# A change to a kernel

A Trainium2 kernel in Tile for eight cores. Each change is traced through the code before it is run; then its result is given, and at the end why.

## The inputs

From the reference program:

~~~python
kernel_name = 'mk_seq_preln_d1_jaxref_r8_5cc6df'
_drawn_inputs = setup_float32
def setup_float32(seed: int=0):
    np.random.seed(seed)
    _w = jnp.asarray
    def _L0_attn_setup():
        import jax, jax.numpy as jnp
        import numpy as np
        HEADS = 16
        DIM_HEAD = 64
        ROT_DIM = 32
        SCALE = DIM_HEAD ** (-0.5)
        def _rope(x):
            n = x.shape[2]
            inv_freq = 1.0 / 10000.0 ** (jnp.arange(0, ROT_DIM, 2, dtype=jnp.float32) / ROT_DIM)
            ang = jnp.arange(n, dtype=jnp.float32)[:, None] * inv_freq[None, :]
            cos, sin = (jnp.cos(ang), jnp.sin(ang))
            x_rot, x_pass = (x[..., :ROT_DIM], x[..., ROT_DIM:])
            x1 = x_rot[..., 0::2]
            x2 = x_rot[..., 1::2]
            y1 = x1 * cos - x2 * sin
            y2 = x2 * cos + x1 * sin
            y = jnp.stack([y1, y2], axis=-1).reshape(x_rot.shape)
            return jnp.concatenate([y, x_pass], axis=-1)
        key = jax.random.key(0)
        ks = jax.random.split(key, 5)
        b, n, d = (4, 256, 128)
        inner = HEADS * DIM_HEAD
        return {'queries': jax.random.normal(ks[0], (b, n, d), jnp.float32), 'Wq': jax.random.normal(ks[1], (d, inner), jnp.float32) * d ** (-0.5), 'Wkv': jax.random.normal(ks[2], (d, 2 * inner), jnp.float32) * d ** (-0.5), 'Wout': jax.random.normal(ks[3], (inner, d), jnp.float32) * inner ** (-0.5), 'bout': jnp.zeros((d,), jnp.float32)}
    _L0_attn_in = _L0_attn_setup()
    def _L0_ffn_setup():
        import jax, jax.numpy as jnp
        import numpy as np
        D_MODEL, D_FF, RANK = (128, 512, 32)
        B, S = (4, 512)
        key = jax.random.key(0)
        ks = jax.random.split(key, 7)
        return {'x': jax.random.normal(ks[0], (B, S, D_MODEL), dtype=jnp.float32), 'U1': jax.random.normal(ks[1], (D_MODEL, RANK), dtype=jnp.float32) * 0.02, 'V1': jax.random.normal(ks[2], (RANK, D_FF), dtype=jnp.float32) * 0.02, 'b1': jnp.zeros((D_FF,), dtype=jnp.float32), 'U2': jax.random.normal(ks[3], (D_FF, RANK), dtype=jnp.float32) * 0.02, 'V2': jax.random.normal(ks[4], (RANK, D_MODEL), dtype=jnp.float32) * 0.02, 'b2': jnp.zeros((D_MODEL,), dtype=jnp.float32)}
    _L0_ffn_in = _L0_ffn_setup()
    _d = {'L0_attn_queries': _L0_attn_in['queries'], 'L0_attn_Wq': _L0_attn_in['Wq'], 'L0_attn_Wkv': _L0_attn_in['Wkv'], 'L0_attn_Wout': _L0_attn_in['Wout'], 'L0_attn_bout': _L0_attn_in['bout'], 'L0_ffn_U1': _L0_ffn_in['U1'], 'L0_ffn_V1': _L0_ffn_in['V1'], 'L0_ffn_b1': _L0_ffn_in['b1'], 'L0_ffn_U2': _L0_ffn_in['U2'], 'L0_ffn_V2': _L0_ffn_in['V2'], 'L0_ffn_b2': _L0_ffn_in['b2']}
    _x0 = _d['L0_attn_queries']
    _d['L0_attn_queries'] = jax.random.normal(jax.random.fold_in(jax.random.key(0), 1), (4, 1024, 128), dtype=_x0.dtype)
    del _x0
    return _d
def setup_float32(seed=0):
    import zlib
    import numpy as np
    out = dict(_drawn_inputs(seed))
    spreads = {'L0_attn_bout': (0.0, 0.1), 'L0_ffn_b1': (0.0, 0.8), 'L0_ffn_b2': (0.0, 0.336)}
    factors = {'L0_ffn_U1': 8.0, 'L0_ffn_V1': 8.0, 'L0_ffn_U2': 8.0, 'L0_ffn_V2': 8.0}
    for name, (base, spread) in spreads.items():
        noise = np.random.default_rng([zlib.crc32(name.encode()), seed]).standard_normal(out[name].shape)
        drawn = base * np.exp(spread * noise) if base else spread * noise
        out[name] = jnp.asarray(drawn.astype(out[name].dtype))
    for name, factor in factors.items():
        out[name] = (out[name] * factor).astype(out[name].dtype)
    return out
def setup_inputs():
    return {k: jnp.asarray(v).astype(jnp.bfloat16) for k, v in setup_float32(0).items()}
~~~

## The kernel

This version passes the check below. Parts that the changes do not touch are left out, as marked.

~~~python
import ml_dtypes
import numpy as np
import concourse.bass as bass
from concourse import mybir
from concourse.libnrt import (
    CoreAddress,
    get_dma_mask_from_physical,
    logical_to_physical_core_id,
)
A = mybir.AluOpType
F = mybir.ActivationFunctionType
ET = mybir.EngineType
BF = mybir.dt.bfloat16
F32 = mybir.dt.float32
SCALE = 0.125
PLAN = """
S8 S9 V0.1 E8 CV0.1 P1.3 S10 E9 CP1.3 S11 A0.0 T1_1.0 A0.1 P1.2 E10 A0.2 A0.3 CP1.2 A0.4 A0.5 A0.6 E11 S12
T1_1.3 T1_1.2 A0.7 P1.1 T2_1.0 R0 E12 S13 N0 S14 CP1.1 A1.0 T3_1.0 A1.1 A1.2 E13 T2_1.3 A1.3 O0 A1.4 A1.5
T3_1.3 A1.6 A1.7 OC0 E14 S15 R1 S16 N1 V1.0 E15 A2.0 A2.1 CV1.0 A2.2 A2.3 A2.4 A2.5 A2.6 T2_1.2 E16 A2.7 O1
T2_1.1 R2 S17 OC1 S18 N2 E17 T3_1.2 V1.1 A3.0 CV1.1 S19 E18 A3.1 P2.0 A3.2 A3.3 E19 CP2.0 S20 A3.4 T1_1.1 A3.5
O2 E20 A3.6 A3.7 T3_1.1 OC2 S21 R3 S22 N3 E21 P2.3 T1_2.0 A4.0 XB CP2.3 S23 E22 S24 A4.1 O3 A4.2 E23 A4.3 OC3
A4.4 T2_2.0 A4.5 A4.6 A4.7 P2.2 R4 E24 S25 N4 T3_2.0 S26 CP2.2 A5.0 E25 A5.1 A5.2 T1_2.3 A5.3 O4 A5.4 T2_2.3
# ... lines 23 to 38 left out
ON_DVE = ((1, 3), (1, 2))
EPS = 1e-5
def input_shard_spec():
    return {"L0_attn_queries": (("core_a", "core_b"), "hbm", None)}
def _rope_tables():
    p = np.arange(128)
    d = p % 64
    inv = 1.0 / 10000.0 ** (np.arange(0, 32, 2, dtype=np.float64) / 32)
    freq = np.where(d < 32, inv[np.minimum(d // 2, 15)], 0.0)
    sign = np.where(d < 32, np.where(d % 2 == 0, -1.0, 1.0), 0.0)
    tab = np.zeros((2, 128, 4, 2, 256), np.float64)
    for hf in range(2):
        pos = np.zeros(1024)
        for slot in range(8):
            half, n = hf if slot < 4 else (1 - hf), slot % 4
            lane = np.arange(128)
            row = n // 2 * 256 + 2 * lane + n % 2
            pos[slot * 128 : slot * 128 + 128] = half * 512 + row
        ang = freq[:, None] * pos[None, :]
        tab[hf, :, :, 0] = np.cos(ang).reshape(128, 4, 256)
        tab[hf, :, :, 1] = (np.sin(ang) * sign[:, None]).reshape(128, 4, 256)
    return tab.reshape(2 * 128, 2048).astype(ml_dtypes.bfloat16)
def _route(arm, rank):
    logical = arm.logical - arm.logical % 8 + rank
    phys = logical_to_physical_core_id(logical, arm.node_id_4)
    to = CoreAddress.from_physical(phys)
    return dict(
        pid=to.pnc,
        routing_id=to.rid,
        dma_engine_mask=get_dma_mask_from_physical(arm.pa.phys, phys),
    )
def kernel(tc, ins, outs):
    nc = tc.nc
    x_d = ins["L0_attn_queries"][:].rearrange("b n d -> (b n) d")
    wq_d, wkv_d, wo_d = ins["L0_attn_Wq"], ins["L0_attn_Wkv"], ins["L0_attn_Wout"]
    out_d = outs[0][:].rearrange("b n d -> (b n) d")
    tab_d = nc.inline_tensor(_rope_tables(), name="rope_tab")
    idn_d = nc.inline_tensor(np.eye(128).astype(ml_dtypes.bfloat16), name="idn_tab")
    from contextlib import ExitStack
    with ExitStack() as st:
# ... lines 79 to 85 left out
        def T(shape, dt, name):
            return one.tile(shape, dt, name=name)
        xs = T([128, 4, 128], BF, "xs")
        tab01 = [T([128, 2, 256], BF, f"tab0{c}") for c in range(2)]
        tab = T([128, 4, 2, 256], BF, "tab")
# ... lines 91 to 109 left out
        xn = T([128, 4, 128], BF, "xn")
        xnT = T([128, 1024], BF, "xnT")
        QT = [T([128, 1024], BF, f"QT{j}") for j in range(4)]
        KT = [T([128, 1024], BF, f"KT{j}") for j in range(4)]
        V = [T([128, 8, 2, 65], BF, f"V{j}") for j in range(4)]
        o_sb = T([128, 8, 512], BF, "o_sb")
        OT = T([128, 4, 1024], BF, "OT")
        rs = T([128, 18, 4], F32, "rs")
        part = [T([128, 2, 128], F32, f"part{i}") for i in range(2)]
        recv = [T([128, 2, 128], F32, f"recv{i}") for i in range(2)]
        xb = T([128, 4, 128], F32, "xb")
        xr = T([128, 4, 128], F32, "xr")
        x2 = T([128, 4, 128], F32, "x2")
        W1 = T([128, 512], BF, "W1")
        W2 = T([128, 4, 128], BF, "W2")
        u1T = T([32, 128], BF, "u1T")
        u2T = T([32, 512], BF, "u2T")
        st2 = T([128, 4, 6], F32, "st2")
        mv2 = T([128, 4, 2], F32, "mv2")
        rstd2 = T([128, 4], F32, "rstd2")
        xn2 = T([128, 4, 128], BF, "xn2")
        xn2T = T([128, 512], BF, "xn2T")
        HT = [T([128, 4, n], BF, f"HT{n}_{c}") for c, n in enumerate((256, 128, 128))]
        land = [T([128, 8, 256 + 2 * c], BF, f"land{c}") for c in range(2)]
        xall = T([128, 8, 512], BF, "xall")
        safe = T([128, 18, 4], F32, "safe")
        safe_row, who = T([128, 1], F32, "safe_row"), T([128, 1], BF, "who")
        flag = T([1, 1], mybir.dt.int32, "flag")
        for s, eng in enumerate((nc.sync, nc.scalar)):
            eng.dma_start(
                out=xs[:, 2 * s : 2 * s + 2, :],
                in_=x_d[256 * s : 256 * s + 256, :].rearrange("(p n) d -> p n d", n=2),
            )
        nc.sync.dma_start(out=idn[:], in_=idn_d[:, :])
        nc.scalar.preload_act_table_set("natural_log_exp_and_others")
        sp_pid = nc.sync.partition_id()
        sp_hf = sp_pid % 2
        a_pid = nc.scalar.partition_id()
        a_hf = a_pid % 2
        nc.scalar.dma_start(out=wk0[:], in_=wkv_d[:, bass.ds(a_hf * 512, 128)])
        nc.sync.dma_start(out=wq0[:], in_=wq_d[:, bass.ds(sp_hf * 512, 128)])
        tab_rs = tab_d[bass.ds(sp_hf * 128, 128), :].rearrange("p (c a b) -> p c a b", c=4, a=2)
        for c in range(2):
            nc.sync.dma_start(out=tab01[c][:], in_=tab_rs[:, c, :, :])
        nc.sync.dma_start(out=tab[:], in_=tab_rs)
        nc.sync.dma_start(out=wv[:], in_=wkv_d[:, bass.ds(sp_hf * 512 + 1024, 512)])
        nc.sync.dma_start(out=wk[:], in_=wkv_d[:, bass.ds(sp_hf * 512 + 128, 384)])
        nc.sync.dma_start(out=wq[:], in_=wq_d[:, bass.ds(sp_hf * 512 + 128, 384)])
        nc.sync.dma_start(out=bo[:], in_=ins["L0_attn_bout"][:].partition_broadcast(128))
        nc.sync.dma_start(
            out=wo[:], in_=wo_d[bass.ds(sp_hf * 512, 512), :].rearrange("(j p) d -> p j d", p=128)
        )
        nc.sync.dma_start(out=u1[:], in_=ins["L0_ffn_U1"][:, :])
        nc.sync.dma_start(out=v1[:], in_=ins["L0_ffn_V1"][:, :])
        nc.sync.dma_start(out=u2[:], in_=ins["L0_ffn_U2"][:, :].rearrange("(t p) r -> p t r", p=128))
        nc.sync.dma_start(out=v2[:], in_=ins["L0_ffn_V2"][:, :])
        man = st.enter_context(
            tc.manual_schedule(engines={ET.PE, ET.Activation, ET.DVE, ET.Pool})
        )
        cc = cs.enter_context(
            tc.collective(
                replica_groups=[list(range(8))],
                shared_outs=[t[:] for t in recv + land] + [xnT[:, 512:1024], xall[:]],
                sems=8,
            )
        )
        nc.vector.memset(warm[:], 0.0)
        nc.vector.memset(eps[:], EPS)
        nc.vector.memset(ones[:], 1.0)
        nc.vector.memset(mhalf[:], -0.5)
        nc.vector.memset(b1[:], 0.0)
        nc.vector.memset(b2[:], 0.0)
        nc.sync.dma_start(out=b1[0:1, :], in_=ins["L0_ffn_b1"][:].rearrange("(a f) -> a f", a=1))
        nc.sync.dma_start(out=b2[0:1, :], in_=ins["L0_ffn_b2"][:].rearrange("(a f) -> a f", a=1))
        def m_tile(shape=(128, 512), dt=F32):
            return psM.tile(list(shape), dt, name="M")
        def b_tile(bank, shape, dt=F32):
            return psT.tile(list(shape), dt, name=f"bank{bank}", offset=2048 * bank)
        wt = b_tile(4, (128, 512))
        def keep_warm(bank, times):
            for _ in range(times):
                nc.tensor.matmul(bank, warm[:, 0:128], warm[:], start=True, stop=True)
        keep_warm(wt[:], 8)
        def ln_stats(src, stat, mvt, lo, hi):
            for n in range(lo, hi):
                nc.vector.bn_stats(stat[:, n, :], src[:, n, :])
            for n in range(lo, hi):
                nc.vector.bn_aggr(mvt[:, n, :], stat[:, n, :])
        def ln_rstd(mvt, rst, lo, hi, eng=nc.vector):
            eng.tensor_scalar(out=rst[:, lo:hi], in0=mvt[:, lo:hi, 1], scalar1=EPS, scalar2=None, op0=A.add)
            nc.gpsimd.tensor_tensor(out=rst[:, lo:hi], in0=rst[:, lo:hi], in1=mhalf[:, 0 : hi - lo], op=A.pow)
        def ln_apply(src, mvt, rst, dst, lo, hi, eng=nc.vector):
            for n in range(lo, hi):
                eng.tensor_scalar(
                    out=dst[:, n, :],
                    in0=src[:, n, :],
                    scalar1=mvt[:, n, 0:1],
                    scalar2=rst[:, n : n + 1],
                    op0=A.subtract,
                    op1=A.mult,
                )
        def transpose2(src, lo, out):
            for i in range(2):
                nc.tensor.transpose(out[:, i * 128 : i * 128 + 128], src[:, lo + i, :], idn[:])
        def cols(c, n=256):
            return slice(c * n, c * n + n)
        def proj2(w, ws, c, a, b):
            nc.tensor.matmul(a, w[:], xnT[:, cols(c)], start=True, stop=True)
            nc.tensor.matmul(b, ws[:], xnT[:, cols(c)], start=True, stop=True)
        def rope_psum(a, b, dst, c, eng=nc.vector):
            t1 = wrk.tile([128, 256], BF, name="t1")
            t2 = wrk.tile([128, 256], BF, name="t2")
            nc.vector.tensor_tensor(out=t1[:], in0=a, in1=tab[:, c, 0, :], op=A.mult)
            nc.vector.tensor_tensor(out=t2[:], in0=b, in1=tab[:, c, 1, :], op=A.mult)
            eng.tensor_tensor(out=dst[:, cols(c)], in0=t1[:], in1=t2[:], op=A.add)
        held = {}
        def qk_project(j, i):
            held["m"] = m = m_tile()
            w = (wk, wq)[i % 2]
            nc.tensor.matmul(
                m[:], w[:, (j - 1) * 128 : j * 128], xnT[:, cols(i // 2, 512)], start=True, stop=True
            )
        def qk_evacuate(j, i):
            r, sw, t1 = (wrk.tile([128, 2, 256], BF, name=n) for n in ("raw", "swp", "t1w"))
            held["qk", j, i] = r, sw, t1
            nc.vector.tensor_copy(r[:].rearrange("p a n -> p (a n)"), held["m"][:])
            rv, sv = (t[:].rearrange("(c t) a n -> t c (a n)", t=2) for t in (r, sw))
            for t in range(2):
                nc.sync.dma_start(out=sv[t], in_=rv[1 - t])
        def qk_rotate(j, i, step, eng=nc.gpsimd):
            r, sw, t1 = held["qk", j, i][:3]
            half = i // 2
            tb = tab[:, 2 * half : 2 * half + 2, :, :]
            if step == 1:
                nc.vector.tensor_tensor(out=t1[:], in0=r[:], in1=tb[:, :, 0, :], op=A.mult)
            elif step == 2:
                t2 = wrk.tile([128, 2, 256], BF, name="t2w")
                held["qk", j, i] = r, sw, t1, t2
                eng.tensor_tensor(out=t2[:], in0=sw[:], in1=tb[:, :, 1, :], op=A.mult)
            else:
                dst = (KT[j], QT[j])[i % 2][:, cols(half, 512)].rearrange("p (a n) -> p a n", a=2)
                eng.tensor_tensor(out=dst, in0=t1[:], in1=held["qk", j, i][3][:], op=A.add)
        def v_project(j, c):
            held["m"] = m = psA.tile([128, 512], F32, name="acc") if j == 0 else m_tile()
            for i in range(4):
                kt = c * 4 + i
                nc.tensor.matmul(
                    m[:, i * 128 : i * 128 + 128],
                    xnT[:, kt * 128 : kt * 128 + 128],
                    wv[:, j * 128 : j * 128 + 128],
                    start=True,
                    stop=True,
                )
        def v_evacuate(j, c):
            nc.vector.tensor_copy(
                V[j][:, 4 * c : 4 * c + 4, :, 0:64],
                held["m"][:].rearrange("p (t h d) -> p t h d", t=4, h=2),
            )
# ... lines 268 to 280 left out
        def unit(u):
            return units[u]
        def column(n, i, h):
            sub = 0
            if unit(groups[n][0][0])[2] == 1:
                i, sub = divmod(i, 2)
            return 512 * h + 256 * i + 128 * sub
        def s_tile(n):
            return psT.tile([128, 4, 256], F32, name="S", offset=4096 * ((n + 2) % 3))
        def emit_S(n, s=None):
            s = S_tiles[n] = s or s_tile(n)
            flat = s[:].rearrange("p a b -> p (a b)")
            for i, (u, kt) in enumerate(groups[n]):
                j, q0, nq = unit(u)
                for h in range(2):
                    lo = column(n, i, h)
                    nc.tensor.matmul(
                        flat[:, lo : lo + nq * 128],
                        KT[j][h * 64 : h * 64 + 64, kt * 128 : kt * 128 + 128],
                        QT[j][h * 64 : h * 64 + 64, q0 * 128 : (q0 + nq) * 128],
                        start=True,
                        stop=True,
                    )
        def emit_exp(n):
            s = S_tiles.pop(n)
            p = P_tiles[n] = ppp.tile([128, 1024], BF, name="P")
            nc.scalar.activation(p[:], s[:].rearrange("p a b -> p (a b)"), F.Exp, scale=SCALE)
        def acc_view(u):
            nq = unit(u)[2]
            return acc[u][:, 0 : 130 * nq].rearrange("p (h q d) -> p h q d", h=2, q=nq)
# ... lines 311 to 323 left out
        def emit_AV(u, kt):
            j, q0, nq = unit(u)
            if kt == 0:
                acc[u] = b_tile(0, (128, 512)) if u == 17 else psA.tile([128, 512], F32, name="acc")
# ... lines 328 to 340 left out
        def o_cols(u):
            j, q0, nq = unit(u)
            return [o_sb[:, q0 + q, j * 128 : j * 128 + 128] for q in range(nq)]
        def turn(src, m):
            for i, t in enumerate(src):
                nc.tensor.transpose(m[:, i * 128 : i * 128 + 128], t, idn[:])
        def copy_OT(m, u):
            j, q0, nq = unit(u)
            nc.vector.tensor_copy(OT[:, j, q0 * 128 : (q0 + nq) * 128], m)
        def y_matmuls(out, q, js):
            for j in js:
                nc.tensor.matmul(
                    out, OT[:, j, q * 128 : q * 128 + 128], wo[:, j, :], start=(j == 0), stop=(j == 3)
                )
        def y_evacuate(q0):
            m = held["m"]
            if q0 >= 4:
                nc.vector.tensor_copy(part[q0 // 2 - 2][:], m[:])
            else:
                nc.vector.tensor_tensor(out=x2[:, 0:2, :], in0=m[:], in1=xr[:, 0:2, :], op=A.add)
        def w12_product(i):
            if i == 0:
                m = m_tile((32, 640), BF)
                turn([u1[:]] + [u2[:, t, :] for t in range(4)], m)
            elif i == 1:
                m = m_tile()
                nc.tensor.matmul(m[:], u1T[:], v1[:], start=True, stop=True)
            else:
                m = m_tile((128, 4, 128))
                for t in range(4):
                    nc.tensor.matmul(m[:, t, :], u2T[:, t * 128 : t * 128 + 128], v2[:], start=True, stop=True)
            held["m"] = m
        def w12_evacuate(i):
            m = held["m"]
            if i == 0:
                nc.vector.tensor_copy(u1T[:], m[:, 0:128])
                nc.vector.tensor_copy(u2T[:], m[:, 128:640])
            else:
                nc.vector.tensor_copy((W1, W2)[i - 1][:], m[:])
        piece = [(0, 2), (2, 1), (3, 1)]
        def ffn_apply(i):
            lo, n = piece[i]
            ln_apply(x2, mv2, rstd2, xn2, lo, lo + n)
        def ffn_eps(i):
            lo, n = piece[i]
            nc.vector.tensor_scalar(
                out=rstd2[:, lo : lo + n], in0=mv2[:, lo : lo + n, 1], scalar1=EPS, scalar2=None, op0=A.add
            )
        def ffn_pow(i):
            lo, n = piece[i]
            sl = rstd2[:, lo : lo + n]
            nc.gpsimd.tensor_tensor(out=sl, in0=sl, in1=mhalf[:, 0:n], op=A.pow)
        def ffn_turn(i, m):
            lo, n = piece[i]
            turn([xn2[:, lo + k, :] for k in range(n)], m)
        def ffn_copy(i, m):
            lo, n = piece[i]
            nc.vector.tensor_copy(xn2T[:, lo * 128 : (lo + n) * 128], m)
        def ffn_bias(i, up, t0, first=True):
            for t in range(2):
                nc.tensor.matmul(
                    up[:, t, :],
                    b1[:, (t0 + t) * 128 : (t0 + t + 1) * 128],
                    ones[:, 0 : piece[i][1] * 128],
                    start=(first and t == 0),
                    stop=False,
                    skip_group_check=True,
                )
        def ffn_up(i, up, t0):
            lo, n = piece[i]
            for t in range(2):
                nc.tensor.matmul(
                    up[:, t, :],
                    W1[:, (t0 + t) * 128 : (t0 + t + 1) * 128],
                    xn2T[:, lo * 128 : (lo + n) * 128],
                    start=False,
                    stop=True,
                    skip_group_check=True,
                )
        def ffn_gelu(i, up, t0):
            nc.scalar.activation(HT[i][:, t0 : t0 + 2, :], up, F.Gelu_apprx_tanh)
        def ffn_down_first(m, ts):
            for q in range(2):
                if 0 in ts:
                    nc.tensor.matmul(
                        m[:, q, :], ones[:, 0:128], b2[:], start=(q == 0), stop=False, skip_group_check=True
                    )
                for t in ts:
                    nc.tensor.matmul(
                        m[:, q, :],
                        HT[0][:, t, q * 128 : q * 128 + 128],
                        W2[:, t, :],
                        start=False,
                        stop=(t == 3),
                        skip_group_check=True,
                    )
        def ffn_down(i, m, ts):
            for t in ts:
                nc.tensor.matmul(m[:], HT[i][:, t, :], W2[:, t, :], start=False, stop=(t == 3), skip_group_check=True)
        def down_bias(m):
            nc.tensor.matmul(m[:], ones[:, 0:128], b2[:], start=True, stop=False, skip_group_check=True)
        def ffn_land(i, m):
            nc.vector.tensor_tensor(
                out=land[1][:, 0, (i - 1) * 128 : i * 128], in0=m[:], in1=x2[:, 1 + i, :], op=A.add
            )
        def check_sums(step):
            if step == 0:
                nc.vector.tensor_scalar(out=safe[:], in0=rs[:], scalar1=1e-25, scalar2=None, op0=A.is_ge)
            elif step == 1:
                nc.vector.scalar_tensor_tensor(
                    out=safe[:], in0=rs[:], scalar=1e20, in1=safe[:], op0=A.is_le, op1=A.mult
                )
            elif step == 2:
                nc.vector.tensor_reduce(
                    out=safe_row[:],
                    in_=safe[:].rearrange("p a b -> p (a b)"),
                    axis=mybir.AxisListType.X,
                    op=A.min,
                )
            else:
                nc.vector.tensor_scalar(
                    out=land[1][:, 0, 256:257], in0=safe_row[:], scalar1=-1.0, scalar2=1.0, op0=A.mult, op1=A.add
                )
        def proj_k(c, warmth=0):
            k = m_tile()
            keep_warm(k[:], warmth)
            proj2(wk0, wk0s, c, k[:, 0:256], k[:, 256:512])
            return k[:, 0:256], k[:, 256:512], c
        def proj_q(c):
            q = psA.tile([128, 512], F32, name="acc")
            proj2(wq0, wq0s, c, q[:, 0:256], q[:, 256:512])
            return q[:, 0:256], q[:, 256:512], c
        def proj_kq(c, order):
            k, q = m_tile(), psA.tile([128, 512], F32, name="acc")
            k1, q1 = b_tile(2, (128, 256)), b_tile(3, (128, 256))
            parts = [(wk0, k[:, 0:256]), (wk0s, k1[:]), (wq0, q[:, 0:256]), (wq0s, q1[:])]
            for i in order:
                if i is None:
                    nc.tensor.transpose(tp1[:, 128:256], xn[:, 3, :], idn[:])
                else:
                    nc.tensor.matmul(parts[i][1], parts[i][0][:], xnT[:, cols(c)], start=True, stop=True)
            return [p[1] for p in parts[0:2]], [p[1] for p in parts[2:4]]
        def on_act(part):
            t = wrk.tile([128, 256], BF, name="moved")
            nc.scalar.copy(t[:], part)
            return t[:]
        def rope_mult(src, c, i):
            t = wrk.tile([128, 256], BF, name=f"t{i + 1}")
            nc.vector.tensor_tensor(out=t[:], in0=src, in1=tab01[c][:, i, :], op=A.mult)
            return t
        def rope_add(ts, dst, c):
            nc.vector.tensor_tensor(out=dst[:, cols(c)], in0=ts[0][:], in1=ts[1][:], op=A.add)
        for lo in (0, 2):
            ln_stats(xs, stats, mv, lo, lo + 2)
            nc.scalar.activation(rstd[:, lo : lo + 2], mv[:, lo : lo + 2, 1], F.Ln, bias=eps[:])
            nc.scalar.activation(rstd[:, lo : lo + 2], rstd[:, lo : lo + 2], F.Exp, scale=-0.5)
        ln_apply(xs, mv, rstd, xn, 0, 3)
        tp0, tp1 = b_tile(0, (128, 256), BF), b_tile(1, (128, 256), BF)
        transpose2(xn, 0, tp0)
        nc.tensor.transpose(tp1[:, 0:128], xn[:, 2, :], idn[:])
        nc.vector.tensor_copy(xnT[:, cols(0)], tp0[:])
        for ws, w in ((wk0s, wk0), (wq0s, wq0)):
            wv_, wsv = (t[:].rearrange("p (c t) -> p c t", t=2) for t in (w, ws))
            for a in range(2):
                nc.scalar.copy(wsv[:, :, a : a + 1], wv_[:, :, 1 - a : 2 - a])
        ln_apply(xs, mv, rstd, xn, 3, 4)
        k, q = proj_kq(0, (0, 1, None, 3, 2))
        first = s_tile(0)
        keep_warm(first[:, 0:2, :], 3)
        kb, qb = on_act(k[1]), on_act(q[1])
        nc.scalar.copy(xnT[:, cols(1)], tp1[:])
        kt = [rope_mult(k[0], 0, 0)]
        qt = [rope_mult(q[0], 0, 0)]
# ... lines 514 to 516 left out
        rope_add(qt, QT[0], 0)
        for arm in tc.SwitchCoreId([ET.Pool]):
            r = _route(arm, arm.logical % 8 ^ 1)
            for c in range(2):
                cc.remote_dma(xnT[:, cols(2 + c)], xnT[:, cols(c)], remote_sem=cc.sems[c], **r)
            for c in range(2):
                n = bin(r["dma_engine_mask"]).count("1")
                cc.wait_inc(cc.sems[c], n, acquire=[xnT[:, cols(2 + c)]])
        k, q = proj_kq(1, (1, 0, 3, 2))
        kb, qb = on_act(k[1]), on_act(q[1])
# ... lines 527 to 544 left out
        third = s_tile(4)
        keep_warm(third[:, 0:2, :], 1)
        emit_S(4, third)
        rope_psum(*q[:2], QT[0], 2, nc.gpsimd)
        emit_S(5)
        k = proj_k(3, 1)
        rope_psum(*k[:2], KT[0], 3)
        q = proj_q(3)
        rope_psum(*q[:2], QT[0], 3, nc.gpsimd)
        for j in range(4):
            nc.gpsimd.memset(V[j][:, :, :, 64:65], 1.0)
        nc.gpsimd.memset(rs[:], 1.0)
        def exchange(i):
            for arm in tc.SwitchCoreId([ET.Pool]):
                rank = arm.logical % 8
                r = _route(arm, rank ^ 1)
                cc.remote_dma(recv[i][:], part[i][:], remote_sem=cc.sems[2 + i], **r)
                cc.wait_inc(cc.sems[2 + i], bin(r["dma_engine_mask"]).count("1"), acquire=[recv[i][:]])
            sl = slice(2 * i, 2 * i + 2)
            nc.gpsimd.tensor_tensor(out=xr[:, sl, :], in0=xb[:, sl, :], in1=recv[i][:], op=A.add)
        for arm in tc.SwitchCoreId([ET.Pool]):
            rank = arm.logical % 8
            nc.gpsimd.memset(who[:], float(rank == 0))
            if rank:
                cc.remote_dma(
                    xall[:, rank, :],
                    xs[:].rearrange("p n d -> p (n d)"),
                    remote_sem=cc.sems[7],
                    **_route(arm, 0),
                )
                for t in land:
                    nc.gpsimd.memset(t[:], 0.0)
        emit_exp(4)
        emit_exp(5)
        emit_S(6)
        emit_S(7)
        v_project(0, 0)
        v_evacuate(0, 0)
        qk_project(1, 0)
        qk_evacuate(1, 0)
        emit_exp(6)
        emit_exp(7)
        def step_XB():
            for n in range(4):
                nc.gpsimd.tensor_tensor(out=xb[:, n, :], in0=xs[:, n, :], in1=bo[:], op=A.add)
        def hold(key, tile):
            held[key] = tile
            return tile
        def add_x2(i, y):
            nc.vector.tensor_tensor(out=x2[:, 1 + i, :], in0=y[:], in1=xr[:, 1 + i, :], op=A.add)
        def y_half(q0, q):
            if q == 0:
                held["m"] = m_tile((128, 2, 128))
            y_matmuls(held["m"][:, q, :], q0 + q, range(4))
        def stats(n):
            nc.vector.bn_stats(st2[:, n, :], x2[:, n, :])
        def aggr(lo, n):
            for k in range(lo, lo + n):
                nc.vector.bn_aggr(mv2[:, k, :], st2[:, k, :])
        steps = dict(
            XB=step_XB,
            EX0=lambda: exchange(0),
            EX1=lambda: exchange(1),
            YB=lambda: y_matmuls(hold("m", m_tile((128, 128)))[:], 2, range(4)),
            CYB=lambda: add_x2(1, held["m"]),
# ... lines 610 to 626 left out
            H1b=lambda: ffn_bias(0, hold("u1", psA.tile([128, 2, 256], F32, name="acc"))[:], 2),
# ... lines 628 to 635 left out
            YC=lambda: y_matmuls(hold("yC", b_tile(5, (128, 128)))[:], 3, range(3)),
            YD=lambda: y_matmuls(held["yC"][:], 3, [3]),
            CYD=lambda: add_x2(2, held["yC"]),
# ... lines 639 to 642 left out
            X2=lambda: ffn_apply(2),
            U2=lambda: ffn_turn(2, hold("t", b_tile(3, (128, 128), BF))),
            CU2=lambda: ffn_copy(2, held["t"][:]),
            TL=lambda: nc.scalar.preload_act_table_set("gelu_apprx_tanh_and_others"),
            GA0=lambda: ffn_gelu(0, held["u0"][:], 0),
            GA1=lambda: ffn_gelu(0, held["u1"][:], 2),
            GB=lambda: nc.scalar.activation(HT[1][:], held["uB"][:], F.Gelu_apprx_tanh),
            GC0=lambda: ffn_gelu(2, held["uC"][:, 0:2], 0),
            GC1=lambda: ffn_gelu(2, held["uC"][:, 2:4], 2),
            DA0=lambda: ffn_down_first(hold("dA", b_tile(0, (128, 2, 128)))[:], (0, 1)),
            DA1=lambda: ffn_down_first(held["dA"][:], (2, 3)),
            LA=lambda: nc.vector.tensor_tensor(
                out=land[0][:, 0, :].rearrange("p (n d) -> p n d", n=2), in0=held["dA"][:], in1=x2[:, 0:2, :], op=A.add
            ),
            DB=lambda: (down_bias(hold("dB", m_tile((128, 128)))), ffn_down(1, held["dB"], range(4))),
            LB=lambda: ffn_land(1, held["dB"]),
            D0=lambda: down_bias(hold("dC", b_tile(1, (128, 128)))),
            D1=lambda: ffn_down(2, held["dC"], (0, 1)),
            D2=lambda: ffn_down(2, held["dC"], (2, 3)),
            LC=lambda: ffn_land(2, held["dC"]),
        )
        for op in PLAN:
            kind = op.rstrip("0123456789._")
            rest = op[len(kind) :]
            if op in steps:
                steps[op]()
            elif kind == "T":
                step, rest = rest.split("_")
                j, i = map(int, rest.split("."))
                qk_rotate(j, i, int(step), nc.vector if (j, i) in ON_DVE else nc.gpsimd)
            elif "." in rest:
                j, i = map(int, rest.split("."))
# ... lines 675 to 686 left out
            elif op[-1] == "a":
                y_half(int(op[1:-1]), 0)
            elif kind == "Y":
                y_half(int(rest), 1)
            elif kind == "CY":
                y_evacuate(int(rest))
            elif kind == "W":
                w12_product(int(rest))
            elif kind == "CW":
                w12_evacuate(int(rest))
            else:
                check_sums(int(rest))
        sent = [(land[0], slice(0, 256)), (land[1], slice(0, 128)), (land[1], slice(128, 258))]
        for arm in tc.SwitchCoreId([ET.Pool]):
            rank = arm.logical % 8
            if rank:
                for i, (to, sl) in enumerate(sent):
                    cc.remote_dma(to[:, rank, sl], to[:, 0, sl], remote_sem=cc.sems[4 + i], **_route(arm, 0))
            else:
                n = 0
                for src in range(1, 8):
                    phys = logical_to_physical_core_id(arm.logical + src, arm.node_id_4)
                    n += bin(get_dma_mask_from_physical(phys, arm.pa.phys)).count("1")
                cc.wait_inc(cc.sems[7], n, acquire=[xall[:, 1:8, :]])
                for i, (to, sl) in enumerate(sent):
                    cc.wait_inc(cc.sems[4 + i], n, acquire=[to[:, 1:8, sl]])
        ov = out_d.rearrange("(r x) d -> r x d", r=8)
        nc.sync.dma_start(out=ov[:, 0:256, :].rearrange("r (p n) d -> p r (n d)", n=2), in_=land[0][:, :, 0:256])
        for i in range(2):
            nc.sync.dma_start(
                out=ov[:, 256:512, :].rearrange("r (p n) d -> p r n d", n=2)[:, :, i, :],
                in_=land[1][:, :, i * 128 : i * 128 + 128],
            )
        cs.close()
        total = psM.tile([1, 8], F32, name="M")
        nc.tensor.matmul(total[:], who[:], land[1][:, :, 256], start=True, stop=True)
        with nc.allow_low_precision(reason="a sum of eight small integers"):
            nc.vector.tensor_reduce(out=flag[:], in_=total[:], axis=mybir.AxisListType.X, op=A.add)
        bad = nc.values_load(flag[:])
        with tc.If(bad != 0, preferred_fallthrough_block=False):
            turns = iter(range(100))
            def f_tile(shape=(128, 1024), dt=F32):
                return psT.tile(list(shape), dt, name="F", offset=4096 * (next(turns) % 3))
            wvj, woj = T([128, 128], BF, "wvj"), T([128, 128], BF, "woj")
            xa, ob = T([128, 8, 128], F32, "xa"), T([128, 8, 128], BF, "ob")
            qc, oc, oT = (T([128, 128], BF, n) for n in ("qc", "oc", "oT"))
            pr, pT = T([128, 1024], BF, "pr"), T([128, 1024], BF, "pT")
            mx, sm = T([128, 2], F32, "mx"), T([128, 2], F32, "sm")
# ... lines 735 to 738 left out
            st8, mv8, rs8 = T([128, 8, 6], F32, "st8"), T([128, 8, 2], F32, "mv8"), T([128, 8], F32, "rs8")
            nc.vector.tensor_copy(xall[:, 0, :], xs[:].rearrange("p n d -> p (n d)"))
            with tc.For_i(0, 8, 2) as core:
                nc.vector.tensor_copy(x8[:].rearrange("p (r n) d -> p r (n d)", r=2), xall[:, bass.ds(core, 2), :])
                ln_stats(x8, st8, mv8, 0, 8)
                ln_rstd(mv8, rs8, 0, 8)
                ln_apply(x8, mv8, rs8, xn8, 0, 8)
                for c in range(4):
                    tp = f_tile((128, 256), BF)
                    transpose2(xn8, 2 * c, tp)
                    nc.vector.tensor_copy(xnT[:, cols(c)], tp[:])
                nc.vector.tensor_tensor(
                    out=xa[:], in0=x8[:], in1=bo[:].unsqueeze(1).to_broadcast([128, 8, 128]), op=A.add
                )
                with tc.For_i(0, 1024, 128) as jc:
                    for w, dram in (
                        (wq0, wq_d[:, bass.ds(jc, 128)]),
                        (wk0, wkv_d[:, bass.ds(jc, 128)]),
                        (wvj, wkv_d[:, bass.ds(jc + 1024, 128)]),
                        (woj, wo_d[bass.ds(jc, 128), :]),
                    ):
                        nc.gpsimd.dma_start(out=w[:], in_=dram)
                    for ws, w in ((wk0s, wk0), (wq0s, wq0)):
                        wv_, wsv = (t[:].rearrange("p (c t) -> p c t", t=2) for t in (w, ws))
# ... lines 763 to 769 left out
                    for c in range(2):
                        m = m_tile()
                        for i in range(4):
                            nc.tensor.matmul(
                                m[:, i * 128 : i * 128 + 128],
                                xnT[:, (4 * c + i) * 128 : (4 * c + i + 1) * 128],
                                wvj[:],
                                start=True,
                                stop=True,
                            )
                        nc.vector.tensor_copy(
                            V[0][:, 4 * c : 4 * c + 4, :, 0:64], m[:].rearrange("p (t h d) -> p t h d", t=4, h=2)
                        )
                    with tc.For_i(0, 8, 1) as qt:
                        nc.vector.tensor_copy(qc[:], QT[0][:, bass.ds(qt * 128, 128)])
                        for h in range(2):
                            hs = slice(h * 64, h * 64 + 64)
                            s = f_tile()
                            for i in range(2):
                                nc.tensor.matmul(
                                    s[:, i * 512 : i * 512 + 512], qc[hs, :], KT[0][hs, cols(i, 512)], start=True, stop=True
                                )
                            nc.vector.tensor_reduce(
                                out=mx[:, h : h + 1], in_=s[:], axis=mybir.AxisListType.X, op=A.max
                            )
                            nc.vector.tensor_scalar(
                                out=mx[:, h : h + 1], in0=mx[:, h : h + 1], scalar1=-SCALE, scalar2=None, op0=A.mult
                            )
                            nc.scalar.activation(pr[:], s[:], F.Exp, bias=mx[:, h : h + 1], scale=SCALE)
# ... lines 799 to 802 left out
                            a = psA.tile([128, 512], F32, name="acc")
# ... lines 804 to 808 left out
                            nc.vector.tensor_scalar(
                                out=oc[:, hs], in0=a[:, 0:64], scalar1=sm[:, h : h + 1], scalar2=None, op0=A.mult
                            )
                        m = m_tile((128, 128), BF)
                        nc.tensor.transpose(m[:], oc[:], idn[:])
                        nc.vector.tensor_copy(oT[:], m[:])
                        y = psA.tile([128, 512], F32, name="acc")
                        nc.tensor.matmul(y[:, 0:128], oT[:], woj[:], start=True, stop=True)
                        xq = xa[:, bass.ds(qt, 1), :].rearrange("p a d -> p (a d)")
                        nc.vector.tensor_tensor(out=xq, in0=y[:, 0:128], in1=xq, op=A.add)
                with tc.For_i(0, 8, 1) as qt:
                    nc.vector.tensor_copy(xc[:], xa[:, bass.ds(qt, 1), :].rearrange("p a d -> p (a d)"))
                    nc.vector.bn_stats(sc[:], xc[:])
                    nc.vector.bn_aggr(mc[:], sc[:])
                    nc.vector.tensor_scalar(out=rc[:], in0=mc[:, 1:2], scalar1=EPS, scalar2=None, op0=A.add)
                    nc.gpsimd.tensor_tensor(out=rc[:], in0=rc[:], in1=mhalf[:, 0:1], op=A.pow)
                    nc.vector.tensor_scalar(
                        out=xh[:], in0=xc[:], scalar1=mc[:, 0:1], scalar2=rc[:], op0=A.subtract, op1=A.mult
                    )
                    m = m_tile((128, 128), BF)
# ... lines 829 to 831 left out
                    for t in range(4):
                        w = slice(t * 128, t * 128 + 128)
                        nc.tensor.matmul(up[:, t, :], b1[:, w], ones[:, 0:128], start=True, stop=False)
                        nc.tensor.matmul(up[:, t, :], W1[:, w], xhT[:], start=False, stop=True)
                    nc.scalar.activation(hc[:], up[:], F.Gelu_apprx_tanh)
                    y = psA.tile([128, 512], F32, name="acc")
                    nc.tensor.matmul(y[:, 0:128], ones[:, 0:128], b2[:], start=True, stop=False)
                    for t in range(4):
                        nc.tensor.matmul(y[:, 0:128], hc[:, t, :], W2[:, t, :], start=False, stop=(t == 3))
                    nc.vector.tensor_tensor(
                        out=ob[:, bass.ds(qt, 1), :].rearrange("p a d -> p (a d)"), in0=y[:, 0:128], in1=xc[:], op=A.add
                    )
                for n in range(4):
                    nc.gpsimd.dma_start(
                        out=out_d[bass.ds(core * 512 + n * 256, 256), :].rearrange("(p n) d -> p n d", n=2),
                        in_=ob[:, 2 * n : 2 * n + 2, :],
                    )
~~~

## The check

Each version is built for the chip and then run in the instruction-level simulator with its race detector on. The run must end, and the outputs must be finite and agree with the reference within bounds. A version can fail by a data race, a semaphore race, a deadlock, NaN or inf, wrong values, a read of memory that it has not written, or a refusal by the build. The simulator fills memory that was never written with NaN and refuses most reads of bytes that still belong to an earlier tile. Tile gives a tile its slot at its first write; tiles of one tag take their slots in the order in which the code first writes them, while other ready work may be reordered; a deadlock over slots is found when the kernel is built.

## Change 1, to the kernel above

~~~diff
--- before.py
+++ after.py
@@ -52,7 +52,7 @@
         for slot in range(8):
             half, n = hf if slot < 4 else (1 - hf), slot % 4
             lane = np.arange(128)
-            row = n // 2 * 256 + 2 * lane + n % 2
+            row = 2 * lane + n if n < 2 else n * 128 + 2 * (lane % 64) + lane // 64
             pos[slot * 128 : slot * 128 + 128] = half * 512 + row
         ang = freq[:, None] * pos[None, :]
         tab[hf, :, :, 0] = np.cos(ang).reshape(128, 4, 256)
@@ -130,15 +130,18 @@
         xn2 = T([128, 4, 128], BF, "xn2")
         xn2T = T([128, 512], BF, "xn2T")
         HT = [T([128, 4, n], BF, f"HT{n}_{c}") for c, n in enumerate((256, 128, 128))]
-        land = [T([128, 8, 256 + 2 * c], BF, f"land{c}") for c in range(2)]
+        landA = T([128, 8, 256], BF, "landA")
+        land = [T([64, 8, 260], BF, f"land{c}") for c in range(2)]
+        mine = [T([128, 132], BF, f"mine{c}") for c in range(2)]
         xall = T([128, 8, 512], BF, "xall")
         safe = T([128, 18, 4], F32, "safe")
         safe_row, who = T([128, 1], F32, "safe_row"), T([128, 1], BF, "who")
         flag = T([1, 1], mybir.dt.int32, "flag")
-        for s, eng in enumerate((nc.sync, nc.scalar)):
-            eng.dma_start(
-                out=xs[:, 2 * s : 2 * s + 2, :],
-                in_=x_d[256 * s : 256 * s + 256, :].rearrange("(p n) d -> p n d", n=2),
+        nc.sync.dma_start(out=xs[:, 0:2, :], in_=x_d[0:256, :].rearrange("(p n) d -> p n d", n=2))
+        for t in range(2):
+            nc.scalar.dma_start(
+                out=xs[64 * t : 64 * t + 64, 2:4, :],
+                in_=x_d[256:512, :].rearrange("(n q t) d -> t q n d", n=2, t=2)[t],
             )
         nc.sync.dma_start(out=idn[:], in_=idn_d[:, :])
         nc.scalar.preload_act_table_set("natural_log_exp_and_others")
@@ -169,7 +172,7 @@
         cc = cs.enter_context(
             tc.collective(
                 replica_groups=[list(range(8))],
-                shared_outs=[t[:] for t in recv + land] + [xnT[:, 512:1024], xall[:]],
+                shared_outs=[t[:] for t in recv + [landA] + land] + [xnT[:, 512:1024], xall[:]],
                 sems=8,
             )
         )
@@ -441,7 +444,7 @@
             nc.tensor.matmul(m[:], ones[:, 0:128], b2[:], start=True, stop=False, skip_group_check=True)
         def ffn_land(i, m):
             nc.vector.tensor_tensor(
-                out=land[1][:, 0, (i - 1) * 128 : i * 128], in0=m[:], in1=x2[:, 1 + i, :], op=A.add
+                out=mine[i - 1][:, 2:130], in0=m[:], in1=x2[:, 1 + i, :], op=A.add
             )
         def check_sums(step):
             if step == 0:
@@ -459,7 +462,12 @@
                 )
             else:
                 nc.vector.tensor_scalar(
-                    out=land[1][:, 0, 256:257], in0=safe_row[:], scalar1=-1.0, scalar2=1.0, op0=A.mult, op1=A.add
+                    out=mine[1][:, 0:132:130],
+                    in0=safe_row[:].to_broadcast([128, 2]),
+                    scalar1=-1.0,
+                    scalar2=1.0,
+                    op0=A.mult,
+                    op1=A.add,
                 )
         def proj_k(c, warmth=0):
             k = m_tile()
@@ -554,6 +562,8 @@
         for j in range(4):
             nc.gpsimd.memset(V[j][:, :, :, 64:65], 1.0)
         nc.gpsimd.memset(rs[:], 1.0)
+        for t in mine:
+            nc.gpsimd.memset(t[:], 0.0)
         def exchange(i):
             for arm in tc.SwitchCoreId([ET.Pool]):
                 rank = arm.logical % 8
@@ -572,8 +582,9 @@
                     remote_sem=cc.sems[7],
                     **_route(arm, 0),
                 )
-                for t in land:
-                    nc.gpsimd.memset(t[:], 0.0)
+                nc.gpsimd.memset(land[1][:], 0.0)
+            else:
+                nc.gpsimd.memset(land[1][:, 0, :], 0.0)
         emit_exp(4)
         emit_exp(5)
         emit_S(6)
@@ -652,7 +663,7 @@
             DA0=lambda: ffn_down_first(hold("dA", b_tile(0, (128, 2, 128)))[:], (0, 1)),
             DA1=lambda: ffn_down_first(held["dA"][:], (2, 3)),
             LA=lambda: nc.vector.tensor_tensor(
-                out=land[0][:, 0, :].rearrange("p (n d) -> p n d", n=2), in0=held["dA"][:], in1=x2[:, 0:2, :], op=A.add
+                out=landA[:, 0, :].rearrange("p (n d) -> p n d", n=2), in0=held["dA"][:], in1=x2[:, 0:2, :], op=A.add
             ),
             DB=lambda: (down_bias(hold("dB", m_tile((128, 128)))), ffn_down(1, held["dB"], range(4))),
             LB=lambda: ffn_land(1, held["dB"]),
@@ -696,30 +707,47 @@
                 w12_evacuate(int(rest))
             else:
                 check_sums(int(rest))
-        sent = [(land[0], slice(0, 256)), (land[1], slice(0, 128)), (land[1], slice(128, 258))]
         for arm in tc.SwitchCoreId([ET.Pool]):
             rank = arm.logical % 8
             if rank:
-                for i, (to, sl) in enumerate(sent):
-                    cc.remote_dma(to[:, rank, sl], to[:, 0, sl], remote_sem=cc.sems[4 + i], **_route(arm, 0))
+                r = _route(arm, 0)
+                cc.remote_dma(landA[:, rank, :], landA[:, 0, :], remote_sem=cc.sems[4], **r)
+                for c in range(2):
+                    for t in range(2):
+                        cc.remote_dma(
+                            land[c][:, rank, 130 * t : 130 * t + 130],
+                            mine[c][64 * t : 64 * t + 64, 2 * t : 2 * t + 130],
+                            remote_sem=cc.sems[5 + c],
+                            **r,
+                        )
             else:
                 n = 0
                 for src in range(1, 8):
                     phys = logical_to_physical_core_id(arm.logical + src, arm.node_id_4)
                     n += bin(get_dma_mask_from_physical(phys, arm.pa.phys)).count("1")
                 cc.wait_inc(cc.sems[7], n, acquire=[xall[:, 1:8, :]])
-                for i, (to, sl) in enumerate(sent):
-                    cc.wait_inc(cc.sems[4 + i], n, acquire=[to[:, 1:8, sl]])
+                cc.wait_inc(cc.sems[4], n, acquire=[landA[:, 1:8, :]])
+                for c in range(2):
+                    cc.wait_inc(cc.sems[5 + c], 2 * n, acquire=[land[c][:, 1:8, :]])
         ov = out_d.rearrange("(r x) d -> r x d", r=8)
-        nc.sync.dma_start(out=ov[:, 0:256, :].rearrange("r (p n) d -> p r (n d)", n=2), in_=land[0][:, :, 0:256])
-        for i in range(2):
+        nc.sync.dma_start(out=ov[:, 0:256, :].rearrange("r (p n) d -> p r (n d)", n=2), in_=landA[:])
+        for c in range(2):
+            rows = ov[:, 256 + 128 * c : 384 + 128 * c, :]
+            for t in range(2):
+                nc.scalar.dma_start(
+                    out=rows[0].rearrange("(p n) d -> n p d", n=2)[t], in_=mine[c][64 * t : 64 * t + 64, 2:130]
+                )
             nc.sync.dma_start(
-                out=ov[:, 256:512, :].rearrange("r (p n) d -> p r n d", n=2)[:, :, i, :],
-                in_=land[1][:, :, i * 128 : i * 128 + 128],
+                out=rows[1:8].rearrange("r (p n) d -> p r (n d)", n=2), in_=land[c][:, 1:8, 2:258]
             )
         cs.close()
         total = psM.tile([1, 8], F32, name="M")
-        nc.tensor.matmul(total[:], who[:], land[1][:, :, 256], start=True, stop=True)
+        for i, (w, flags) in enumerate(
+            ((who, mine[1][:, 0:132:130]), (who[0:64], land[1][:, :, 0]), (who[0:64], land[1][:, :, 258]))
+        ):
+            nc.tensor.matmul(
+                total[:, 0 : flags.shape[1]], w[:], flags, start=(i == 0), stop=(i == 2), skip_group_check=True
+            )
         with nc.allow_low_precision(reason="a sum of eight small integers"):
             nc.vector.tensor_reduce(out=flag[:], in_=total[:], axis=mybir.AxisListType.X, op=A.add)
         bad = nc.values_load(flag[:])
@@ -841,8 +869,15 @@
                     nc.vector.tensor_tensor(
                         out=ob[:, bass.ds(qt, 1), :].rearrange("p a d -> p (a d)"), in0=y[:, 0:128], in1=xc[:], op=A.add
                     )
-                for n in range(4):
+                for n in range(0, 4, 2):
                     nc.gpsimd.dma_start(
                         out=out_d[bass.ds(core * 512 + n * 256, 256), :].rearrange("(p n) d -> p n d", n=2),
                         in_=ob[:, 2 * n : 2 * n + 2, :],
                     )
+                    for t in range(2):
+                        nc.gpsimd.dma_start(
+                            out=out_d[bass.ds(core * 512 + n * 256 + 256, 256), :].rearrange(
+                                "(n q t) d -> t q n d", n=2, t=2
+                            )[t],
+                            in_=ob[64 * t : 64 * t + 64, 2 * n + 2 : 2 * n + 4, :],
+                        )
~~~

### Trace

1. Hunks in order.
 - `_rope_tables`: `row` for slots 2 and 3 of each half.
 - Tiles: `landA` [128,8,256]; `land` becomes two [64,8,260]; new `mine` two [128,132]. The `xs[:, 2:4]` load becomes two ACT-queue DMAs of 64 partitions.
 - `shared_outs` gains `landA`.
 - `ffn_land` writes `mine[i - 1][:, 2:130]`; `check_sums(3)` writes `mine[1][:, 0:132:130]`.
 - Pool memsets: `mine` on every core; `land[1]` whole on ranks 1 to 7, `land[1][:, 0, :]` on rank 0; `landA` and `land[0]` get none.
 - `LA` writes `landA[:, 0, :]`.
 - Sends: one on sems[4], two each on sems[5] and sems[6]; waits n, 2n, 2n. Output DMAs are rewritten, with four on the ACT queue.
 - `total`: three matmuls into one [1,8] PSUM tile.
 - Fallback stores: slots 2, 3 and 6, 7 use the new row order.

2. Row order against the load. For slots 2 and 3 the DRAM view is `"(n q t) d -> t q n d"` with n=2, t=2, so q=64 and row = 256 + 128n' + 2q + t, landing in partition 64t+q, slot 2+n'. The table gives `n * 128 + 2 * (lane % 64) + lane // 64`; with lane = 64t+q and n = 2+n' that is 256 + 128n' + 2q + t. Lane 0 slot 2: 256 both ways. Lane 70 slot 3: 384+12+1 = 397, and t=1, q=6, n'=1 gives 256+128+12+1 = 397. Lane 127 slot 3: 384+126+1 = 511 both ways. Slots 0 and 1 keep 2·lane+n. The two DMAs cover partitions 0-63 and 64-127, so all of `xs` is written; both sides are [64,2,128].

3. Does any lane-paired user of `xs` see a mixed order? `xb`, `recv`, `xr`, `x2` and `part` are indexed by slot and lane, and the partner core loads by the same rule. The partner's keys sit in slots 4 to 7, and the table uses `1 - hf` there with the same row formula. Consistent.

4. Column arithmetic of the sends. `mine[c][64 * t : 64 * t + 64, 2 * t : 2 * t + 130]` goes to `land[c][:, rank, 130 * t : 130 * t + 130]`.
 - t=0: source columns 0..129 to 0..129, so the flag at 0, the pad at 1, data at 2..129.
 - t=1: source columns 2..131 to 130..259, so data at 130..257, the flag (source 130) at 258, the pad at 259.
 Data is thus contiguous in 2:258, exactly the width of `land[c][:, 1:8, 2:258]`. Row q carries t=0 then t=1, and `rows[1:8]` viewed `"r (p n) d -> p r (n d)"` wants row 2p+n: it matches 128c + 2q + t. Shapes are [64,7,256] on both sides. Rank 0's own rows go through `"(p n) d -> n p d"`[t], row 2p+t, from partition 64t+p: also right. Columns 1 and 131 are zero from the memset of `mine`; in `mine[0]` columns 0 and 130 are too. Every sent byte has a writer.

5. Semaphores. Each source posts its engine mask's bit count per remote DMA. sems[4] gets one DMA from each of 7 sources: n. sems[5+c] gets two from each: `2 * n`. Could partial arrivals of one DMA fill in for another? The DMA page warns that shared in-flight semaphores mislead at intermediate values; here a single wait asks for the whole sum, so it passes only when every increment is in. Both DMAs keep the same `r`, so the count per DMA is the mask's, as for the one wait it replaces. sems[7] is unchanged and all indices stay below 8.

6. `check_sums(3)`. Slice 0:132:130 gives columns 0 and 130, two elements; `safe_row[:].to_broadcast([128, 2])` is a step-0 read of [128,1]. VectorE works in SBUF here, both operands start at partition 0, and the bf16 output is element aligned. `ffn_land` writes 2..129, disjoint. The Pool memset of `mine` is issued long before, and Tile adds the cross-engine wait on those bytes.

7. The three matmuls. First: `who` [128,1] against [128,2], `total[:, 0:2]`, start=True. Then [64,1] against [64,8] at flag column 0, and again at 258, start=False. Do columns 2..7 pick up stale data? The Trainium skill's PSUM page says a `first_mm` clears the written bits of the whole 2 KiB bank in the touched quadrant. So the second matmul adds in columns 0 and 1 and overwrites in 2..7, and the third adds in all eight. Every column is defined before the reduce. Contraction partitions agree at 0-63, and matmuls complete in order.
 For those reads, `land[1][:, 0, 0]` and `[:, 0, 258]` are zeroed on rank 0 by the new else arm; 1:8 come from the wire. On other ranks the whole `land[1]` is zeroed, so `who`=0 multiplies 0, never NaN. `bad` is therefore 0 for good sums.

8. The removed memsets. On ranks 1 to 7, `landA[:, 1:8, :]` and `land[0][:, 1:8, :]` have no local writer: `LA` fills only index 0, and the `rank` slice is written at the destination core, rank 0. Yet every core issues `in_=landA[:]` and `in_=land[c][:, 1:8, 2:258]`. Those DMAs copy the NaN fill into the out tensor of ranks 1 to 7. Is that output compared? Before the change those cores stored zeros in the rows of other ranks, which could not agree with the reference, and the version passed. So the result is core 0's copy, complete after the waits. No arithmetic consumes these NaN bytes: the matmuls touch only `land[1]`. Whether a bare DMA of unwritten bytes is itself refused on an unjudged core is not shown by the printed lines; the stated mechanism is the NaN fill, and a refusal only for bytes of an earlier tile. `landA` and `land` come from `T`, with their own slots. This stays the open risk.

9. Cross-core races. Remote writes into rank 0 hit indices 1..7; local writes on rank 0 hit `landA[:, 0, :]` and `land[1][:, 0, :]`. Disjoint. Output reads on sync follow the acquires. The rank 0 memset of `land[1]` overlaps nothing that arrives.

10. Output on the ACT queue. Four DMAs read `mine` after `LB`, `LC` and the flag write; Tile waits on DVE. Their DRAM rows (256..511 of r=0) are disjoint from `rows[1:8]` and from the landA rows. Nothing later writes `mine`, so no later write has to wait for these reads. The later fallback stores to the same DRAM are tracked by Tile and are not taken when `bad` is 0.

11. Fallback stores. n=0: slots 0,1 to rows 0..255, slots 2,3 to 256..511 in the (n q t) order; n=2: offset 512, slots 4,5, then 6,7 at 768. This matches step 2.

12. Space. Per partition, land was 4096+4128 = 8224 bytes; now it is 4096 + 2·4160 + 2·264 = 12944. Growth is about 4.6 KiB; some tiles are in omitted lines, so no total can be formed.

13. Weighing. Layout, counts and written bits close. The riskiest access is the output DMA of unwritten `landA` and `land[0]` on ranks 1 to 7; for core 0 it closes with `cc.wait_inc(cc.sems[4], n, acquire=[landA[:, 1:8, :]])` and the 2n waits, and for the others with the fact that their output already held zeros. If that copy is policed, the failure would be NaN or an unwritten read. The forecast is a pass.

Verdict before the run: it passes the check (chance of passing: 69 in 100).

### Result

The version read memory that it had not written, or went out of bounds.

~~~text
concourse.bass_interp.WorkerFailure: Worker process crashed during simulation: 7 (exit code 1), 8 (exit code 1)
Worker 7 raised RuntimeError: Attempt to read data for sbuf tensor landA_175 (id: 69) accessed memory that's partially uninitialized
(The other workers' errors are in this exception's `raised`, and on stderr.)
~~~

## Trying a fix

Step 8 found it: worker 7's `landA_175` is `landA`, whose indices 1 to 7 lack a local writer on ranks 1 to 7 yet are read by `in_=landA[:]`. The refusal covers unwritten bytes too. `land[0]` shares the slip, so both need the arm's memset.

~~~diff
--- before.py
+++ after.py
@@ -583,5 +583,6 @@
                     **_route(arm, 0),
                 )
-                nc.gpsimd.memset(land[1][:], 0.0)
+                for t in [landA] + land:
+                    nc.gpsimd.memset(t[:], 0.0)
             else:
                 nc.gpsimd.memset(land[1][:, 0, :], 0.0)
~~~

On ranks 1 to 7 every byte of `landA` and both `land` tiles then has a writer before the output DMAs, and `LA` overwrites index 0 later. Rank 0 gets indices 1 to 7 by the sends and is unchanged. No tile or count is added. What remains is a fault hidden behind the first one, in the doubled sends or in the three matmuls into `total`; both recount correctly, so a pass is likely. Chance of passing: 88 in 100.

The patched version passed the check.

The pass confirms that the memset in the ranks 1 to 7 arm cures the fault; the patched version was not run on a chip. It gives back the narrowed memset, and zeroes more than the reads need: `LA` already writes `landA[:, 0, :]`, and nothing printed reads `land[0][:, 0, :]`. Slices 1 to 7 of both tiles would be a narrower place to mend. The `land[0]` part was not tested alone.

## Why change 1 failed

The rule is in the check as printed: a read of memory that the version has not written fails it. The message names `landA` and not the reading instruction; the only printed read of its slices 1 to 7 is the output DMA's `in_=landA[:]`. So this holds for a plain output DMA, and on a core that receives no landing slices. In the kernel before change 1, the loop `for t in land: nc.gpsimd.memset(t[:], 0.0)` gave these reads their writer on ranks 1 to 7. The unwritten bytes would go into rows that `_route(arm, 0)` shows only rank 0 assembles; what a chip would do with them was not run.

The trace in hindsight. Step 8 found the bytes and their readers, then let them go. It wrote "the stated mechanism is the NaN fill, and a refusal only for bytes of an earlier tile", though the check as printed lists "a read of memory that it has not written" among the failures. It also left open what an "unjudged core" may read, though the check as printed exempts no core. Its sentence "Those DMAs copy the NaN fill into the out tensor of ranks 1 to 7" was false as well: the simulator refused the read. The removed `for t in land` memset, on the seven ranks that receive no landing slices, was the sign: it was the writer of those reads.

Step 13 then closed the risk for the other cores with "the fact that their output already held zeros", which concerns values and not whether the bytes were written.

The row order of step 2, the semaphore counts of step 5 and the written bits of step 7 hold, and the patched version keeps them.

To carry over. When a landing buffer is split or renamed and its memset is narrowed, list for each rank who writes every slice that an unconditional output DMA reads; a rank that sends its slices and receives none has no remote writer for the slices that arrive elsewhere.
